# A change to a kernel

A Trainium2 kernel in raw Bass. Each change is traced through the code before it is run; then its result is given, and at the end why.

## The inputs

From the reference program:

~~~python
kernel_name = 'mk_seq_postln_d1_jaxref_r4_234f24'
~~~

The reference program's inputs, by name, type and shape:

~~~text
L0_attn_x: float32 [8, 512, 256]
L0_attn_Wq: float32 [256, 256]
L0_attn_Wk: float32 [256, 256]
L0_attn_Wv: float32 [256, 512]
L0_attn_Wg: float32 [256, 512]
L0_attn_Wo: float32 [512, 256]
L0_attn_gn_weight: float32 [128]
L0_ffn_w_gate: int32 [768, 256]
L0_ffn_w_up: int32 [768, 256]
L0_ffn_w_down: int32 [256, 768]
~~~

## The kernel

This version passes the check below. Parts that the changes do not touch are left out, as marked.

~~~python
from contextlib import ExitStack
import numpy as np
import concourse.bass as bass
from concourse import mybir
F32 = mybir.dt.float32
F32R = mybir.dt.float32r
I32 = mybir.dt.int32
ALU = mybir.AluOpType
ACT = mybir.ActivationFunctionType
P = 128
D = 256
KD = D // P
H = 4
DK = 64
DV = 128
V = H * DV
HID = 768
HB = HID // P
SEQ = 512
TS = SEQ // P
EPS = 1e-5
ROPE_BASE = 10000.0
SCALE = float(np.float32(1.0 / 127.0))
X1T_LAG, DOWN_LAG = 3, 6
WARM_UP = 8
FFN_LAG = 4
NATURAL = 2 * TS
FFN_PARTS = 6
def rope_tables():
# ... lines 30 to 40 left out
    for a in range(2):
        for e in range(2):
            rows = slice(a * DK + e * (DK // 2), a * DK + (e + 1) * (DK // 2))
# ... lines 44 to 48 left out
def build_block(nc, xT, x, w_proj, w_o, gn, w_ffn, rope, rope_by_row, out):
    tokens = x.shape[0]
    NT = tokens // P
# ... lines 52 to 54 left out
    with ExitStack() as ctx:
        def sb(name, shape, dt=F32):
            return ctx.enter_context(nc.sbuf_tensor(name, shape, dt))
        def bank(name):
            return ctx.enter_context(nc.psum_tensor(name, [P, 512], F32))
        def sem(name):
            return ctx.enter_context(nc.semaphore(name))
        NF = KD * 2 * HID + HB * D
        NFP = FFN_PARTS
        LINE = 16
        wp_hi = sb("wp_hi", [P, 3, KD, 512], F32R)
        wp_lo = sb("wp_lo", [P, 3, KD, 512], F32R)
        wo_hi = sb("wo_hi", [P, H, D], F32R)
        wo_lo = sb("wo_lo", [P, H, D], F32R)
# ... lines 69 to 73 left out
        wo_raw = sb("wo_raw", [P, H, D])
        wf_int = sb("wf_int", [P, NF], I32)
# ... lines 76 to 83 left out
        x_sb = sb("x_sb", [P, 4, D])
# ... lines 85 to 88 left out
        z1 = sb("z1", [P, D])
# ... lines 90 to 99 left out
        x1 = sb("x1", [P, 4, D])
        h_hi = sb("h_hi", [P, 2, HB, 2 * P], F32R)
        h_lo = sb("h_lo", [P, 2, HB, 2 * P], F32R)
        wf_hi = sb("wf_hi", [P, NF + 4 * LINE], F32R)
        wf_lo = sb("wf_lo", [P, NF + 4 * LINE], F32R)
        gn_sb = sb("gn_sb", [P, 1])
        eps = sb("eps", [P, H])
        half_neg = sb("half_neg", [P, H])
        silu_first = sb("silu_first", [P, 1])
        wide_rows = sb("wide_rows", [P, NFP])
        wide_parts = sb("wide_parts", [P, 1])
        wide_flag = sb("wide_flag", [P, 1], I32)
        ms = sb("ms", [P, 2, H])
        ms_eps = sb("ms_eps", [P, 2, H])
        rms = sb("rms", [P, 2, H])
        st1 = sb("st1", [P, 6])
        mv1 = sb("mv1", [P, 2])
# ... lines 117 to 127 stand in the diff
        def ffn_part(c):
            return slice(c * NF // NFP, (c + 1) * NF // NFP)
        def ffn_kept(c):
            shift = 3 * LINE if c * NF // NFP >= KD * 2 * HID else 0
            return slice(c * NF // NFP + shift, (c + 1) * NF // NFP + shift)
        def gate_up(w, k, kind, hb):
            at = (k * 2 + kind) * HID + hb * P
            return w[:, at:at + P]
        def down_w(w, hb):
            at = KD * 2 * HID + 3 * LINE + hb * D
            return w[:, at:at + D]
        b_rows = [bank("b_rows0"), bank("b_rows1")]
        b_turn = bank("b_turn")
        b_head = [bank("b_head0"), bank("b_head1")]
        b_state = bank("b_state")
        b_ffn = [bank("b_ffn0"), bank("b_ffn1")]
        wp_in = [sem(f"wp_in{c}") for c in range(3 * KD)]
        wo_in, gn_in = sem("wo_in"), sem("gn_in")
        wf_in = [sem(f"wf_in{c}") for c in range(NFP)]
        rope_in = [sem(f"rope_in{t}") for t in range(TS)]
        rope_q_in = [sem(f"rope_q_in{r}") for r in range(2)]
        xT_in = [sem(f"xT_in{r}") for r in range(2)]
        x_in = [sem(f"x_in{r}") for r in range(2)]
        ones_filled, consts = sem("ones_filled"), sem("consts")
        wp_high, wp_split = sem("wp_high"), sem("wp_split")
        wo_scaled, wo_high, wo_split = sem("wo_scaled"), sem("wo_high"), sem("wo_split")
        filled, wf_high, wf_split = sem("filled"), sem("wf_high"), sem("wf_split")
        low_squared, wide_summed, wide_known = sem("low_squared"), sem("wide_summed"), sem("wide_known")
        xT_high, xT_first, xT_split = sem("xT_high"), sem("xT_first"), sem("xT_split")
        qk_done, v_done, g_done = sem("qk_done"), sem("v_done"), sem("g_done")
        rot_parts, rotated = sem("rot_parts"), sem("rotated")
        k_parts, q_cosines = sem("k_parts"), sem("q_cosines")
        q_parts, q_rotated = sem("q_parts"), sem("q_rotated")
        q_first_done, q_first_copied, q_first_turned = sem("q_first_done"), sem("q_first_copied"), sem("q_first_turned")
        qkT_done, qkT_kept = sem("qkT_done"), sem("qkT_kept")
        v_copied, g_gated = sem("v_copied"), sem("g_gated")
        scores_done, masked = sem("scores_done"), sem("masked")
        o_done, state_done = sem("o_done"), sem("state_done")
        state_half, state_kept = sem("state_half"), sem("state_kept")
        squared, ms_ready, rms_ready, y_ready = sem("squared"), sem("ms_ready"), sem("rms_ready"), sem("y_ready")
        yT_done, yT_high, yT_split = sem("yT_done"), sem("yT_high"), sem("yT_split")
        wo_done, z1_ready, z1_stats, z1_moments = sem("wo_done"), sem("z1_ready"), sem("z1_stats"), sem("z1_moments")
        z1_var, z1_rstd, x1_ready = sem("z1_var"), sem("z1_rstd"), sem("x1_ready")
        x1T_done, x1T_high, x1T_split = sem("x1T_done"), sem("x1T_high"), sem("x1T_split")
        x1_kept = sem("x1_kept")
        ffn_done = [sem(f"ffn_done{j}") for j in range(3)]
        silu_done = [sem(f"silu_done{j}") for j in range(3)]
        h_ready = [sem(f"h_ready{j}") for j in range(3)]
        h_high = [sem(f"h_high{j}") for j in range(3)]
# ... lines 177 to 182 stand in the diff
        def half(h):
            return slice((h % 2) * DK, (h % 2 + 1) * DK)
        def head_bank(n, a):
            return b_ffn[a] if is_slot(n, 1) else b_head[a]
        def update_bank(s, t, j):
            return b_state[:, 0:2 * DV] if j == 0 else x1_bank(s, t)[:, 256:256 + 2 * DV]
        def scores_of(n, h):
            return head_bank(n, h % 2)[:, (h // 2) * P:(h // 2 + 1) * P]
        def o_of(n, h):
            return head_bank(n, h % 2)[:, 256 + (h // 2) * DV:256 + (h // 2 + 1) * DV]
        def exists(n, lo=0):
            return not isinstance(n, int) or lo <= n < NT
        def is_slot(s, n):
# ... lines 196 to 202 left out
        def row_bank(t, k):
            return b_rows[(5 * t + k) % 2]
        def x2_of(n, r):
            return v_sb[:, r, 0:D] if isinstance(n, int) and n >= NT - 2 else x2[:, r, :]
# ... lines 207 to 214 left out
        def has_q(s, t):
            return t % 2 == 0 or exists(s + 1)
        def qk_bank(s, t):
            return row_bank(t, 0 if natural(s) else 2)
        def v_bank(s, t):
            if not natural(s):
                return row_bank(t, 0)
            return b_ffn[1] if is_slot(s, 0) else row_bank(t, 1 if without_down(s) else 2)
        def g_bank(s, t):
            return b_ffn[0] if is_slot(s, 0) else row_bank(t, 3)
        def wo_bank(s, t):
            return b_rows[1] if is_slot(s, NT) else b_rows[0] if is_slot(s, NT + 1) else row_bank(t, 4)
        def down_bank(s, t):
# ... lines 228 to 233 stand in the diff
            for s in range(FIRST_LOOP * TS):
                slot(s, s // TS, s % TS, s + 2 < NT)
            with eng.Fori(FIRST_LOOP, NSEQ - 1) as q:
                for t in range(TS):
                    slot(TS * q + t, q, t, True)
            for s in range(NT - TS, NT):
                slot(s, s // TS, s % TS, s + 2 < NT)
            drain()
        def back(q, t, lag):
            d = t - lag
            return q + d // TS, d % TS
        block = ctx.enter_context(nc.Block())
        @block.sync
        def _(sp):
            def load_xT(pair, ring):
                sp.dma_start(xT_raw[:, ring], xT[bass.ds(pair * P, P), :].rearrange("p (k n) -> p k n", k=KD)).then_inc(xT_in[ring], 16)
            def load_x(pair, ring):
                rows = x[bass.ds(pair * 2 * P, 2 * P), :].rearrange("(a p) d -> p a d", p=P)
                sp.dma_start(x_sb[:, 2 * ring:2 * ring + 2, :], rows).then_inc(x_in[ring], 16)
# ... lines 253 to 262 left out
            sp.dma_start(wo_raw[:], w_o).then_inc(wo_in, 16)
# ... lines 264 to 277 left out
            def slot(s, q, t):
                ring = t // 2
                pair = 2 * q + t // 2 + 2
                if natural(s) and t % 2 == 1 and not is_slot(s, 1):
                    sp.wait_ge(xT_split, s + 1)
                    load_xT(pair, ring)
                if not natural(s) and t % 2 == 0 and (not isinstance(s, int) or 2 * pair < NT):
                    sp.wait_ge(xT_split, s + 2)
                    load_xT(pair, ring)
# ... lines 287 to 292 left out
                if exists(n):
                    tn = back(q, t, DOWN_LAG + 2)[1]
                    sp.wait_ge(x2_ready, n + 1)
                    if is_slot(n, NT - 1):
                        sp.dma_start(out[n * P:(n + 1) * P, 0:P], x2_of(n, tn % 2)[:, 0:P]).then_inc(stored[tn % 2], 16)
                    else:
                        sp.dma_start(out[bass.ds(n * P, P), :], x2_of(n, tn % 2)).then_inc(stored[tn % 2], 16)
            def drain():
                for s in range(NT, LAST):
                    slot(s, s // TS, s % TS)
                for r in range(2):
                    sp.wait_ge(stored[r], 16 * (NT // 2))
# ... lines 305 to 307 left out
        def _(pe):
# ... lines 309 to 317 left out
            row_stages = [(0, v_copied), (DOWN_LAG + 1, z2_ready), (0, rot_parts), (0, g_gated), (2, z1_ready)]
            first_row_stages = [row_stages[2], row_stages[1], row_stages[0], *row_stages[3:]]
            turn_stages = [(2, yT_split), (0, qkT_kept)]
            def split_product(dst, stat, mov, begun=False, more=False, last_waits=None):
                n = len(stat)
                for i in range(n):
                    (sh, sl), (mh, ml) = stat[i], mov[i]
                    passes = [(sh, mh), (sh, ml), (sl, mh)]
                    passes = [p for p in passes if p[0] is not None and p[1] is not None]
                    for j, (a, b) in enumerate(passes):
                        if last_waits and i == n - 1 and j == len(passes) - 1:
                            last_waits()
                        mm = pe.matmul(dst, a, b, start=(i == 0 and j == 0 and not begun),
                                       stop=(i == n - 1 and j == len(passes) - 1 and not more),
                                   skip_group_check=begun or more)
                return mm
            def projection_passes(dst, stat, mov, whole):
                passes = [(sh if st == 0 else sl, mh if mt == 0 else ml)
                          for (sh, sl), (mh, ml) in zip(stat, mov) for st, mt in ((0, 0), (0, 1), (1, 0))]
# ... lines 337 to 340 left out
                for c, cols in enumerate((slice(0, 256), slice(256, 512))):
                    for i in range(whole, n):
                        a, b = passes[i]
                        mm = pe.matmul(dst[:, cols], a, b[:, cols], start=c == 0 and i == 0, stop=i == n - 1,
                                       skip_group_check=True)
                return mm
            def turn_qk(s, q, t):
                if exists(s):
                    pe.wait_ge(rotated, s + 1)
                    wait_bank(s, 1, turn_stages)
                    for b in range(0 if natural(s) else 2, 4):
                        mm = pe.transpose(b_turn[:, b * P:(b + 1) * P], qk[:, t % 2, b * P:(b + 1) * P], ident[:])
                    mm.then_inc(qkT_done, 1)
            def project(s, q, t, c, done):
                if not exists(s):
                    return
                ring, at = (t // 2) % 2, (t % 2) * P
                stat = [(xT_hi[:, ring, k, at:at + P], xT_lo[:, ring, k, at:at + P]) for k in range(KD)]
                mov = [(wp_hi[:, c, k, :], wp_lo[:, c, k, :]) for k in range(KD)]
# ... lines 360 to 379 left out
                if is_slot(s, 0):
                    for k in range(KD):
                        pe.wait_ge(wp_high, KD * c + k + 1)
                        pe.matmul(dst[:], stat[k][0], mov[k][0], start=k == 0, stop=False, skip_group_check=True)
                        if c == 0 and k == 0:
                            pe.wait_ge(xT_first, 1)
                        pe.matmul(dst[:], stat[k][1], mov[k][0], start=False, stop=False, skip_group_check=True)
                        pe.wait_ge(wp_split, KD * c + k + 1)
                        mm = pe.matmul(dst[:], stat[k][0], mov[k][1], start=False, stop=k == KD - 1,
                                       skip_group_check=True)
                elif is_slot(s, 1) and c == 1:
                    split_product(dst[:], stat[:1], mov[:1], more=True)
                    turn_qk(0, 0, 0)
                    mm = split_product(dst[:], stat[1:], mov[1:], begun=True)
                elif is_slot(s, 1) or c == 2 and natural(s) and s <= FFN_LAG:
                    mm = split_product(dst[:], stat, mov)
                else:
                    mm = projection_passes(dst, stat, mov, (2, 0, 3)[c] if natural(s) else (None, 2, 3)[c])
                mm.then_inc(done, 1)
            def query_block(dst, pair, block, last_waits=None):
                stat = [(wp_hi[:, 0, k, block * P:(block + 1) * P], wp_lo[:, 0, k, block * P:(block + 1) * P])
                        for k in range(KD)]
                mov = [(xT_hi[:, pair, k, :], xT_lo[:, pair, k, :]) for k in range(KD)]
                return split_product(dst[:, 0:256], stat, mov, last_waits=last_waits)
            def keys_and_queries(s, q, t, last_waits=None):
                if not exists(s):
                    return
                ring, at = (t // 2) % 2, (t % 2) * P
# ... lines 408 to 410 left out
                stat = [(xT_hi[:, ring, k, at:at + P], xT_lo[:, ring, k, at:at + P]) for k in range(KD)]
                mov = [(wp_hi[:, 0, k, 256:512], wp_lo[:, 0, k, 256:512]) for k in range(KD)]
                only_k = not has_q(s, t)
                mm = split_product(dst[:, 256:512], stat, mov, last_waits=last_waits if only_k else None)
# ... lines 415 to 417 left out
                if is_slot(s, NATURAL):
                    pe.wait_ge(qkT_kept, s)
                    query_block(b_turn, 0, 0, last_waits).then_inc(q_first_done, 1)
# ... lines 421 to 477 left out
            def retain(s, q, t):
# ... lines 479 to 486 left out
                mm.then_inc(o_done, 1)
# ... lines 488 to 505 left out
            def turn_y(s, q, t):
                n = s - 2
                if exists(n):
# ... lines 509 to 512 left out
                    for h in range(H):
                        mm = pe.transpose(b_turn[:, h * P:(h + 1) * P], y[:, h * P:(h + 1) * P], ident[:])
                    mm.then_inc(yT_done, 1)
            def gate_up_block(s, q, t, j, wide, last_waits=None):
                if not ffn_slot(s):
                    return
                f, ring = s - FFN_LAG, ((t - FFN_LAG) // 2) % 2
                hb, dst = 3 * (t % 2) + j, b_ffn[(3 * t + j) % 2]
# ... lines 521 to 528 left out
                mov = [(x1T_hi[:, ring, k, :], x1T_lo[:, ring, k, :]) for k in range(KD)]
                for kind in range(2):
                    stat = [(gate_up(wf_hi, k, kind, hb), gate_up(wf_lo, k, kind, hb) if wide else None)
                            for k in range(KD)]
                    mm = split_product(dst[:, kind * 256:(kind + 1) * 256], stat, mov,
                                       last_waits=last_waits if kind == 1 else None)
                mm.then_inc(ffn_done[j], 1)
            def attention_out(s, q, t):
                n = s - 2
                if exists(n):
# ... lines 539 to 543 left out
                    elif is_slot(s, NT) or is_slot(s, NT + 1):
                        pe.wait_ge(z2_ready, s - DOWN_LAG)
                    else:
                        wait_bank(s, 4, first_row_stages if natural(s) else row_stages)
                    stat = [(yT_hi[:, h * P:(h + 1) * P], yT_lo[:, h * P:(h + 1) * P]) for h in range(H)]
                    mov = [(wo_hi[:, h, :], wo_lo[:, h, :]) for h in range(H)]
                    split_product(wo_bank(s, t)[:, 0:D], stat, mov).then_inc(wo_done, 1)
            def down(s, q, t, wide, parts=(0, 1, 2), free=None, last_waits=None):
                n = s - DOWN_LAG
                if not exists(n):
                    return
                ring, at = ((t - DOWN_LAG) // 2) % 2, (t % 2) * P
                if 0 in parts:
                    if free:
                        pe.wait_ge(*free)
                    else:
                        wait_bank(s + 1, 1, row_stages)
                for j in parts:
                    pe.wait_ge(h_split[j], s - FFN_LAG if t % 2 == 0 else s - FFN_LAG - 1)
                    stat = [(h_hi[:, ring, hb, at:at + P], h_lo[:, ring, hb, at:at + P]) for hb in (j, 3 + j)]
                    mov = [(down_w(wf_hi, hb), down_w(wf_lo, hb) if wide else None) for hb in (j, 3 + j)]
                    mm = split_product(down_bank(s, t)[:, 0:D], stat, mov, j > 0, j < 2,
# ... lines 566 to 571 stand in the diff
                pe.matmul(b_ffn[1][:, 0:NFP], ones[:], wide_rows[:], start=True, stop=True).then_inc(wide_summed, 1)
            def warm(n):
                for _ in range(n):
                    pe.matmul(b_state[:, 0:P], ones[:], ones[:], start=True, stop=True)
            def first_projection(s, q, t):
                if natural(s):
                    project(s, q, t, 0, qk_done)
                else:
                    project(s, q, t, 1, v_done)
            def to_projections(s, q, t, wide):
                q1, t1 = q, t - 1
                gate_up_block(s - 1, q1, t1, 1, wide)
                down(s - 1, q1, t1, wide)
                if natural(s) and not is_slot(s, FFN_LAG + 1):
# ... lines 586 to 617 left out
            def drain(wide):
# ... lines 619 to 623 left out
                down(*last, wide, (0,), free=(z1_ready, NT - 2))
                turn_qk(*last)
                down(*last, wide, (1,))
                gate_up_block(*last, 1, wide)
                down(*last, wide, (2,), last_waits=lambda: free_heads(*at(0)))
# ... lines 629 to 634 left out
                down(*at(0), wide, (0,), free=(g_gated, NT))
                gate_up_block(*at(0), 0, wide)
                down(*at(0), wide, (1,))
                gate_up_block(*at(0), 1, wide)
                down(*at(0), wide, (2,))
                turn_y(*at(1))
                down(*at(1), wide, (0,), free=(z1_ready, NT - 1))
# ... lines 642 to 644 left out
                gate_up_block(*at(1), 0, wide)
                down(*at(1), wide, (1,))
                gate_up_block(*at(1), 1, wide)
                gate_up_block(*at(1), 2, wide)
                turn_x1(*at(2))
                down(*at(1), wide, (2,))
                down(*at(2), wide, (0,), free=(z1_ready, NT))
                gate_up_block(*at(2), 0, wide)
                gate_up_block(*at(2), 1, wide)
                down(*at(2), wide, (1,))
                gate_up_block(*at(2), 2, wide)
                gate_up_block(*at(3), 0, wide)
                down(*at(2), wide, (2,))
                gate_up_block(*at(3), 1, wide)
# ... lines 659 to 665 stand in the diff
                with pe.Fori(FIRST_LOOP, NSEQ - 1) as q:
                    for t in range(TS):
                        slot(TS * q + t, q, t, wide)
                for s in range(NT - TS, NT):
                    slot(s, s // TS, s % TS, wide)
                drain(wide)
            pe.wait_ge(ones_filled, 1)
            warm(WARM_UP)
            pe.wait_ge(consts, 1)
            for s in range(FFN_LAG + 1):
                first_projection(s, s // TS, s % TS)
                to_projections(s, s // TS, s % TS, False)
                to_outputs(s, s // TS, s % TS)
# ... lines 679 to 689 left out
        def _(act):
            def split_xT(s, q, t):
                ring, at = t // 2, (t % 2) * P
                act.wait_ge(xT_in[ring], 16 * (q + 1))
                if exists(s - 4):
                    act.wait_ge(g_done, s - 3)
                act.copy(xT_hi[:, ring, :, at:at + P], xT_raw[:, ring, :, at:at + P]).then_inc(xT_high, 1)
            def keep_qk(s, q, t):
                n = s - 1
                if exists(n):
# ... lines 700 to 703 left out
                    act.copy(qkT[:, first:4], b_turn[:, first * P:512].rearrange("p (b n) -> p b n", n=P)).then_inc(
                        qkT_kept, 1)
            def turn_quarters(dst, src, a):
                low, high = slice(a * DK, a * DK + DK // 2), slice(a * DK + DK // 2, (a + 1) * DK)
# ... lines 708 to 718 left out
            def copy_first_q():
                act.wait_ge(q_first_done, 1)
                act.copy(q_first[:], b_turn[:, 0:256]).then_inc(q_first_copied, 1)
# ... lines 722 to 725 left out
            def keep_x1(s, q, t):
                n, tn = s - 4, back(q, t, 4)[1]
                if exists(n):
# ... lines 729 to 731 left out
                    if exists(n - 4):
                        act.wait_ge(z2_ready, n - 3)
                    act.copy(x1_late[:, tn, :], x1[:, tn, :]).then_inc(x1_kept, 1)
            def copy_v(s, q, t):
                if exists(s):
                    act.wait_ge(v_done, s + 1)
                    if exists(s - 2):
                        act.wait_ge(o_done, s - 1)
                        act.wait_ge(state_done, states_to(*back(q, t, 2)))
                    act.copy(v_sb[:, t % 2], v_bank(s, t)[:]).then_inc(v_copied, 1)
            def split_x1T(s, q, t):
                n = s - X1T_LAG
                if exists(n):
                    ring, at = ((t - 3) // 2) % 2, ((t - 3) % 2) * P
# ... lines 746 to 748 left out
                    act.copy(x1T_hi[:, ring, :, at:at + P],
# ... lines 750 to 756 left out
            def split_y(s, q, t):
                n = s - 2
                if exists(n):
# ... lines 760 to 762 left out
                    act.copy(yT_hi[:], b_turn[:]).then_inc(yT_high, 1)
            def mean_squares(s, q, t):
                n, tn = s - 1, back(q, t, 1)[1]
                if exists(n):
                    act.wait_ge(o_done, n + 1)
                    if exists(n - 2):
                        act.wait_ge(ms_ready, n - 1)
                    for h in range(H):
                        if h > 0 or exists(n - 1):
                            act.wait_ge(squared, 4 * n + h)
                        act.activation(sq[:], o_of(n, h), ACT.Square, scale=float(DV) ** -0.5,
                                       accum_out=ms[:, tn % 2, h:h + 1]).then_inc(squared, 1)
            def gate(s, t, j):
# ... lines 776 to 783 left out
                act.activation(act_g[:, u], b_ffn[u][:, 0:256], ACT.Silu, scale=SCALE).then_inc(silu_done[j], 1)
            def split_h(s, t, j):
                if not ffn_slot(s):
                    return
                hb, u, f = 3 * (t % 2) + j, (3 * t + j) % 2, s - FFN_LAG
# ... lines 789 to 791 left out
                act.copy(h_hi[:, ((t - FFN_LAG) // 2) % 2, hb], h_full[:, u]).then_inc(h_high[j], 1)
            def split_ffn(c):
                act.wait_ge(wf_in[c], 16)
                act.copy(wf_hi[:, ffn_kept(c)], wf_int[:, ffn_part(c)]).then_inc(wf_high, 1)
            def sum_low_ffn(c):
                act.wait_ge(wf_split, c + 1)
                act.activation(wf_int[:, ffn_part(c)].bitcast(F32), wf_lo[:, ffn_kept(c)].bitcast(F32), ACT.Square,
                               accum_out=wide_rows[:, c:c + 1]).then_inc(low_squared, 1)
            act.wait_ge(filled, 1)
            act.activation(silu_first[:], half_neg[:, 0:1], ACT.Silu)
# ... lines 802 to 911 left out
            def drain():
# ... lines 913 to 945 left out
                split_h(NT + 2, 2, 0)
                split_h(NT + 2, 2, 1)
                gate(NT + 2, 2, 2)
                gate(NT + 3, 3, 0)
                split_h(NT + 2, 2, 2)
                keep_x1(*at(2))
                split_h(NT + 3, 3, 0)
                keep_x1(*at(3))
                gate(NT + 3, 3, 1)
                gate(NT + 3, 3, 2)
                split_h(NT + 3, 3, 1)
                split_h(NT + 3, 3, 2)
                r = (NT - 1) % 2
# ... lines 959 to 965 stand in the diff
        @block.vector
        def _(dve):
            def split_w_proj(c, k):
                dve.wait_ge(wp_high, KD * c + k + 1)
                dve.tensor_tensor(wp_lo[:, c, k], wp_raw[:, c, k], wp_hi[:, c, k].bitcast(F32),
                                  ALU.subtract).then_inc(wp_split, 1)
            def halves(ap):
                return ap.rearrange("p (c e f) -> p c e f", e=2, f=DK // 2)
            def split_ffn(c):
                part, kept = ffn_part(c), ffn_kept(c)
                dve.wait_ge(wf_high, c + 1)
                dve.tensor_tensor(wf_lo[:, kept], wf_int[:, part], wf_hi[:, kept].bitcast(F32),
                                  ALU.subtract).then_inc(wf_split, 1)
            def split_wo():
                dve.wait_ge(wo_scaled, 1)
                dve.tensor_copy(wo_hi[:], wo_raw[:]).then_inc(wo_high, 1)
                dve.wait_ge(wo_high, 1)
                dve.tensor_tensor(wo_lo[:], wo_raw[:], wo_hi[:].bitcast(F32), ALU.subtract).then_inc(wo_split, 1)
            def tell_wide():
                dve.wait_ge(wide_summed, 1)
                dve.tensor_scalar(wide_rows[:], b_ffn[1][:, 0:NFP], 0.0, None, ALU.not_equal, ALU.add,
# ... lines 987 to 989 left out
            def moments_2(n, tn, waited=False):
                if exists(n):
                    if not waited:
                        dve.wait_ge(z2_stats, n + 1)
                    dve.bn_aggr(mv2[:, tn % 2], st2[:, tn % 2]).then_inc(z2_moments, 1)
            def rotate_cos(s, q, t):
                if exists(s):
# ... lines 997 to 1002 left out
                    dve.tensor_tensor(halves(rot_c[:]), halves(qk_bank(s, t)[:]), both, ALU.mult)
            def rotate_sin(s, q, t):
                if exists(s):
                    src, sin = halves(qk_bank(s, t)[:]), rope_sb[:, t, 1]
                    for e in range(2):
                        last = dve.tensor_tensor(halves(rot_s[:])[:, :, e], src[:, :, 1 - e], sin, ALU.mult)
                    last.then_inc(rot_parts, 1)
            def rotate(s, q, t):
                if exists(s):
                    dve.wait_ge(rot_parts, s + 1)
                    if exists(s - DOWN_LAG - 1):
                        dve.wait_ge(z2_stats, s - DOWN_LAG)
# ... lines 1015 to 1017 left out
                    for e, sign in ((0, ALU.subtract), (1, ALU.add)):
# ... lines 1019 to 1021 left out
            def rotate_k(s, q, t):
                if exists(s):
# ... lines 1024 to 1028 left out
                    dve.tensor_tensor(halves(rot_c[:, 256:512]), src,
                                      cos.unsqueeze(2).broadcast_to((P, H, 2, DK // 2)), ALU.mult)
                    for e in range(2):
                        last = dve.tensor_tensor(halves(rot_s[:, 256:512])[:, :, e], src[:, :, 1 - e], sin, ALU.mult)
                    last.then_inc(k_parts if has_q(s, t) else rot_parts, 1)
            def rotate_q(s, q, t):
                if exists(s) and has_q(s, t):
# ... lines 1036 to 1038 left out
                    dve.wait_ge(z2_stats, s - DOWN_LAG)
                    dve.tensor_tensor(rot_c[:, 0:256], qk_bank(s, t)[:, 0:256], rope_q[:, pair, block, 0],
                                      ALU.mult).then_inc(q_cosines, 1)
            def sum_k(s, q, t):
                if exists(s):
# ... lines 1044 to 1049 left out
                    for e, sign in ((0, ALU.subtract), (1, ALU.add)):
# ... lines 1051 to 1054 left out
            def finish_q(s, q, t):
                if not natural(s) and has_q(s, t):
                    pair, block = q_block(t)
                    dve.wait_ge(rot_parts, s + 1)
                    dve.tensor_tensor(rot_s[:, 0:256], q_turn[:], rope_q[:, pair, block, 1], ALU.mult).then_inc(
# ... lines 1060 to 1063 left out
                    dve.tensor_tensor(qT[:, pair, block], rot_c[:, 0:256], rot_s[:, 0:256], ALU.add).then_inc(
                        q_rotated, 1)
            def finish_first_q():
                dve.wait_ge(q_rotated, 1)
                dve.tensor_tensor(rot_c[:, 0:256], q_first[:], rope_q[:, 0, 0, 0], ALU.mult)
                dve.wait_ge(q_first_turned, 1)
                dve.tensor_tensor(rot_s[:, 0:256], q_first_turn[:], rope_q[:, 0, 0, 1], ALU.mult).then_inc(q_parts, 1)
                dve.wait_ge(q_parts, 2)
                dve.tensor_tensor(qT[:, 0, 0], rot_c[:, 0:256], rot_s[:, 0:256], ALU.add).then_inc(q_rotated, 1)
            def hidden(s, t, j):
# ... lines 1074 to 1079 left out
                if j == 2:
                    dve.wait_ge(h_split[0], f + 1)
                elif exists(f - 1):
                    dve.wait_ge(h_split[j + 1], f)
                dve.tensor_tensor(h_full[:, u], b_ffn[u][:, 256:512], act_g[:, u], ALU.mult).then_inc(h_ready[j], 1)
            def norm_1(s, q, t):
                n, tn = s - X1T_LAG, back(q, t, X1T_LAG)[1]
                if exists(n):
                    dve.wait_ge(z1_rstd, n + 1)
                    if exists(n - 4):
                        dve.wait_ge(x1_kept, n - 3)
                        dve.wait_ge(x1T_done, n - 3)
                    dve.tensor_scalar(x1[:, tn, :], z1[:], mv1[:, 0:1], rs1[:, 0:1], ALU.subtract,
                                      ALU.mult).then_inc(x1_ready, 1)
            def norm_2(s, q, t):
                n, (qn, tn) = s - DOWN_LAG - 1, back(q, t, DOWN_LAG + 1)
                r = tn % 2
                if exists(n):
                    dve.wait_ge(z2_rstd, n + 1)
                    if is_slot(n, NT - 2):
                        dve.wait_ge(o_done, NT)
                    elif exists(n - 2):
                        dve.wait_ge(stored[r], 16 * (2 * qn + tn // 2))
                    dve.tensor_scalar(x2_of(n, r), z2[:, r, :], mv2[:, r, 0:1], rs2[:, r, 0:1], ALU.subtract,
                                      ALU.mult).then_inc(x2_ready, 1)
            def mask(s, q, t):
                n = s - 1
                if exists(n):
# ... lines 1108 to 1110 left out
                    if exists(n - 1):
                        dve.wait_ge(o_done, n)
                    by_half = attn[:].rearrange("p (c a) n -> p a c n", a=2)
                    for a in range(2):
                        last = dve.tensor_tensor(by_half[:, a], head_bank(n, a)[:, 0:256].rearrange("p (c n) -> p c n", c=2),
                                                 causal[:].unsqueeze(1).broadcast_to((P, 2, P)), ALU.mult)
                    last.then_inc(masked, 1)
            def split_x1T(s, q, t):
                n = s - X1T_LAG
                if exists(n):
                    ring, at = ((t - 3) // 2) % 2, ((t - 3) % 2) * P
                    dve.wait_ge(x1T_high, n + 1)
                    dve.tensor_tensor(x1T_lo[:, ring, :, at:at + P],
                                      x1_bank(s, t)[:, 0:KD * P].rearrange("p (k n) -> p k n", k=KD),
                                      x1T_hi[:, ring, :, at:at + P].bitcast(F32), ALU.subtract).then_inc(x1T_split, 1)
            def split_y(s, q, t):
                n = s - 2
                if exists(n):
                    dve.wait_ge(yT_high, n + 1)
                    dve.tensor_tensor(yT_lo[:], b_turn[:], yT_hi[:].bitcast(F32), ALU.subtract).then_inc(yT_split, 1)
            def add_lower(s, q, t):
                n, (qn, tn) = s - 1, back(q, t, 1)
                if exists(n) and not is_slot(n, 1) and tn < TS - 1:
# ... lines 1134 to 1137 left out
                    else:
                        dve.tensor_tensor(flat, update_bank(s, t, 1), flat, ALU.add).then_inc(state_half, 1)
            def add_upper(s, q, t):
                n, (qn, tn) = s - 1, back(q, t, 1)
                if exists(n) and tn < TS - 1:
# ... lines 1143 to 1147 left out
                    dve.tensor_tensor(flat, update_bank(s, t, 0), flat, ALU.add).then_inc(state_kept, 1)
            def gated_output(s, q, t):
                n, tn = s - 1, back(q, t, 1)[1]
                if exists(n):
# ... lines 1152 to 1155 left out
                    for h in range(H):
                        cols = slice(h * DV, (h + 1) * DV)
                        last = dve.scalar_tensor_tensor(y[:, cols], o_of(n, h), rms[:, tn % 2, h:h + 1],
                                                        g_sb[:, tn % 2, cols], ALU.mult, ALU.mult)
                    last.then_inc(y_ready, 1)
            def residual_1(s, q, t):
                n, (qn, tn) = s - 2, back(q, t, 2)
                if exists(n):
# ... lines 1164 to 1167 left out
                    dve.tensor_tensor(z1[:], wo_bank(s, t)[:, 0:D], x_sb[:, tn, :], ALU.add).then_inc(z1_ready, 1)
                    dve.wait_ge(z1_ready, n + 1)
                    dve.bn_stats(st1[:], z1[:]).then_inc(z1_stats, 1)
            def moments_1(n, waited=False):
                if exists(n):
                    if not waited:
                        dve.wait_ge(z1_stats, n + 1)
                    dve.bn_aggr(mv1[:], st1[:]).then_inc(z1_moments, 1)
            def residual_2(s, q, t):
                n, tn = s - DOWN_LAG, back(q, t, DOWN_LAG)[1]
                if exists(n):
                    dve.wait_ge(down_done, n + 1)
                    dve.wait_ge(x1_kept, n + 1)
                    if exists(n - 2):
                        dve.wait_ge(x2_ready, n - 1)
                    dve.scalar_tensor_tensor(z2[:, tn % 2], down_bank(s, t)[:, 0:D], SCALE * SCALE, x1_late[:, tn, :],
                                             ALU.mult, ALU.add).then_inc(z2_ready, 1)
            def stats_2(s, q, t):
                n, tn = s - DOWN_LAG, back(q, t, DOWN_LAG)[1]
# ... lines 1187 to 1200 stand in the diff
                              ALU.subtract).then_inc(xT_first, 1)
            for c in range(3):
                for k in range(KD):
                    split_w_proj(c, k)
            def steady_slot(s, q, t):
                prev = (s - 1, *back(q, t, 1))
                norm_2(*prev)
                if is_slot(s, NATURAL + 1):
                    finish_first_q()
                norm_1(s, q, t)
                if not is_slot(s, NATURAL + 1):
                    finish_q(*prev)
                gated_output(*prev)
                hidden(s - 1, t - 1, 1)
                residual_2(*prev)
                stats_2(*prev)
# ... lines 1217 to 1220 left out
                moments_2(s - DOWN_LAG - 1, back(q, t, DOWN_LAG + 1)[1], waited=has_q(s, t))
# ... lines 1222 to 1287 left out
            def slot(s, q, t):
# ... lines 1289 to 1298 left out
                norm_2(*prev)
# ... lines 1300 to 1304 left out
                residual_2(*prev)
                stats_2(*prev)
                rotate(s, q, t)
                moments_2(s - DOWN_LAG - 1, back(q, t, DOWN_LAG + 1)[1], waited=True)
# ... lines 1309 to 1317 left out
            def drain():
# ... lines 1319 to 1325 left out
                residual_2(*last)
                hidden(NT - 1, TS - 1, 1)
                mask(*at(0))
                norm_2(*last)
# ... lines 1330 to 1334 left out
                stats_2(*last)
                gated_output(*at(0))
                hidden(NT, 0, 0)
                moments_2(NT - 7, 1)
                residual_2(*at(0))
                norm_1(*at(1))
                split_y(*at(1))
                stats_2(*at(0))
                hidden(NT, 0, 1)
                moments_2(NT - 6, 2)
# ... lines 1345 to 1350 left out
                norm_2(*at(0))
                hidden(NT + 1, 1, 1)
                split_x1T(*at(2))
                residual_2(*at(1))
                hidden(NT + 1, 1, 2)
                stats_2(*at(1))
                moments_2(NT - 5, 3)
                hidden(NT + 2, 2, 0)
                hidden(NT + 2, 2, 1)
                norm_2(*at(1))
                norm_2(*at(2))
                hidden(NT + 2, 2, 2)
                hidden(NT + 3, 3, 0)
                residual_2(*at(2))
                stats_2(*at(2))
                moments_2(NT - 4, 0)
                hidden(NT + 3, 3, 1)
                hidden(NT + 3, 3, 2)
                residual_2(*at(3))
                norm_2(*at(3))
                stats_2(*at(3))
# ... lines 1372 to 1382 stand in the diff
        def _(pool):
            pool.memset(ones[:], 1.0).then_inc(ones_filled, 1)
            pool.memset(eps[:], EPS)
            pool.memset(ident[:], 0.0)
            pool.memset(causal[:], 1.0)
            pool.memset(half_neg[:], -0.5).then_inc(filled, 1)
            pool.wait_ge(filled, 1)
            pool.affine_select(out=ident[:], in_=ident[:], compare_op=ALU.not_equal, fill=1.0, base=0,
                               pattern=[[-1, P]], channel_multiplier=1)
            pool.affine_select(out=causal[:], in_=causal[:], compare_op=ALU.is_ge, fill=0.0, base=0,
                               pattern=[[1, P]], channel_multiplier=-1).then_inc(consts, 1)
            def split_xT(s, q, t):
                ring, at = t // 2, (t % 2) * P
                if is_slot(s, 1):
                    pool.wait_ge(xT_first, 1)
                pool.wait_ge(xT_high, s + 1)
                pool.tensor_tensor(xT_lo[:, ring, :, at:at + P], xT_raw[:, ring, :, at:at + P],
                                   xT_hi[:, ring, :, at:at + P].bitcast(F32), ALU.subtract).then_inc(
                                       xT_split, 2 if is_slot(s, 1) else 1)
            def split_h(s, t, j):
                if not ffn_slot(s):
                    return
                u, hb = (3 * t + j) % 2, 3 * (t % 2) + j
                ring = ((t - FFN_LAG) // 2) % 2
                pool.wait_ge(h_high[j], s - FFN_LAG + 1)
                pool.tensor_tensor(h_lo[:, ring, hb], h_full[:, u], h_hi[:, ring, hb].bitcast(F32),
                                   ALU.subtract).then_inc(h_split[j], 1)
            def rms_norm(s, q, t):
                n, tn = s - 1, back(q, t, 1)[1]
                if exists(n):
# ... lines 1413 to 1415 left out
                    pool.tensor_tensor(ms_eps[:, tn % 2], ms[:, tn % 2], eps[:], ALU.add).then_inc(ms_ready, 1)
                    pool.wait_ge(ms_ready, n + 1)
                    pool.tensor_tensor(rms[:, tn % 2], ms_eps[:, tn % 2], half_neg[:], ALU.pow).then_inc(rms_ready, 1)
            def inv_std(n, moments, var, rstd, mv, ve, rs):
                if exists(n):
                    pool.wait_ge(moments, n + 1)
                    pool.tensor_tensor(ve, mv[:, 1:2], eps[:, 0:1], ALU.add).then_inc(var, 1)
                    pool.wait_ge(var, n + 1)
                    pool.tensor_tensor(rs, ve, half_neg[:, 0:1], ALU.pow).then_inc(rstd, 1)
            def inv_std_1(s, q, t):
                inv_std(s - 2, z1_moments, z1_var, z1_rstd, mv1[:], ve1[:], rs1[:])
            def inv_std_2(s, q, t):
                r = back(q, t, DOWN_LAG + 1)[1] % 2
                inv_std(s - DOWN_LAG - 1, z2_moments, z2_var, z2_rstd, mv2[:, r], ve2[:, r], rs2[:, r])
            def scale_wo():
                pool.wait_ge(wo_in, 16)
                pool.wait_ge(gn_in, 16)
                flat = wo_raw[:].rearrange("p h n -> p (h n)")
                pool.tensor_tensor(flat, flat, gn_sb[:, 0:1].broadcast_to((P, H * D)), ALU.mult).then_inc(wo_scaled, 1)
# ... lines 1435 to 1466 left out
            def drain():
# ... lines 1468 to 1478 left out
                split_h(NT, 0, 1)
                inv_std_1(*at(1))
                split_h(NT, 0, 2)
                split_h(NT + 1, 1, 0)
                inv_std_2(*at(1))
                split_h(NT + 1, 1, 1)
                split_h(NT + 1, 1, 2)
                inv_std_2(*at(2))
                split_h(NT + 2, 2, 0)
                split_h(NT + 2, 2, 1)
                split_h(NT + 2, 2, 2)
                split_h(NT + 3, 3, 0)
                inv_std_2(*at(3))
# ... lines 1492 to 1500 stand in the diff
    import concourse.bacc as bacc
    from concourse.bass_utils import run_bass_kernel_spmd
    def laid(a):
        return np.ascontiguousarray(np.asarray(a))
    x = laid(L0_attn_x).reshape(-1, D)
    rows = lambda w: w.reshape(-1, P, w.shape[1]).transpose(1, 0, 2)
    proj = np.concatenate([np.asarray(w) for w in (L0_attn_Wq, L0_attn_Wk, L0_attn_Wv, L0_attn_Wg)], 1)
    gate_up = np.concatenate([np.asarray(L0_ffn_w_gate).T, np.asarray(L0_ffn_w_up).T], 1)
    ffn = np.concatenate([rows(gate_up).reshape(P, KD * 2 * HID),
                          rows(np.asarray(L0_ffn_w_down).T).reshape(P, HB * D)], 1)
    rope, rope_by_row = rope_tables()
    arrays = {
        "in_xT": laid(x.reshape(-1, 2 * P, KD, P).transpose(0, 3, 2, 1)).reshape(-1, KD * 2 * P),
# ... lines 1514 to 1528 left out
~~~

## The check

Each version is built for the chip and then run in the instruction-level simulator with its race detector on. The run must end, and the outputs must be finite and agree with the reference within bounds. A version can fail by a data race, a semaphore race, a deadlock, NaN or inf, wrong values, a read of memory that it has not written, or a refusal by the build. The simulator fills memory that was never written with NaN and refuses most reads of bytes that still belong to an earlier tile. The race detector takes semaphore waits and drains, with what follows from them, as order. Queue order serves between TensorE's matmuls and transposes, except in the row-tile case below; on another engine it does not order a compute instruction's write after an earlier compute instruction's read, whatever the distance. It also counts as data races, when nothing orders them, two engines on one PSUM bank and 32-partition quadrant, reads included; two matmuls from different row tiles of one tiling mode into one bank and quadrant; and two Pool instructions in which different Q7 cores both read or both write the same 16 partitions, the cores being counted from each operand's start partition. A wait on an engine's compute instruction covers its earlier compute instructions. Most reads of SBUF or PSUM bytes last written under another tensor's name are refused, padding included.

## Change 1, to the kernel above

~~~diff
--- before.py
+++ after.py
@@ -117,11 +117,16 @@
         ve1 = sb("ve1", [P, 1])
         rs1 = sb("rs1", [P, 1])
         st2 = sb("st2", [P, 2, 6])
+        st_last = sb("st_last", [P, 2, 6])
+        mv_last = sb("mv_last", [P, 2])
+        ve_last = sb("ve_last", [P, 1])
+        rs_last = sb("rs_last", [P, 1])
         mv2 = sb("mv2", [P, 2, 2])
         ve2 = sb("ve2", [P, 2, 1])
         rs2 = sb("rs2", [P, 2, 1])
         wp_raw = wf_int[:, 0:3 * KD * 512].bitcast(F32).rearrange("p (c k n) -> p c k n", c=3, k=KD)
         z2 = wo_raw[:, 0:2, :]
+        z2_last = wo_raw[:, 2, :]
         act_g, h_full, x2, x1_late = (
             wf_int[:, c * 512:(c + n) * 512].bitcast(F32).rearrange("p (r n) -> p r n", r=rings)
             for c, n, rings in ((0, 1, 2), (1, 1, 2), (2, 1, 2), (3, 2, 4)))
@@ -177,6 +182,7 @@
         h_split = [sem(f"h_split{j}") for j in range(3)]
         down_done, z2_ready, z2_stats, z2_moments = sem("down_done"), sem("z2_ready"), sem("z2_stats"), sem("z2_moments")
         z2_var, z2_rstd, x2_ready = sem("z2_var"), sem("z2_rstd"), sem("x2_ready")
+        last_down, last_sums = sem("last_down"), sem("last_sums")
         last_centred, last_half, last_stored = sem("last_centred"), sem("last_half"), sem("last_stored")
         last_var, last_rstd = sem("last_var"), sem("last_rstd")
         stored = [sem(f"stored{r}") for r in range(2)]
@@ -228,6 +234,8 @@
             if isinstance(s, int) and s >= NT - 1:
                 return b_rows[(1, 0, 1, 0, 1, 0, 1)[s - NT + 1]]
             return row_bank(t + 1, 1)
+        def last_down_bank(c):
+            return (b_rows[1], b_turn)[c][:, 0:P]
         def x1_bank(s, t):
             return b_state if isinstance(s, int) and s >= NT else b_ffn[(3 * t) % 2]
         def walk_and_drain(eng, slot, drain):
@@ -566,6 +574,18 @@
                                        last_waits=last_waits if j == parts[-1] else None)
                 if 2 in parts:
                     mm.then_inc(down_done, 1)
+            def last_down_by_halves(wide):
+                ring, at = ((NT - 1) // 2) % 2, ((NT - 1) % 2) * P
+                for j in range(3):
+                    pe.wait_ge(h_split[j], NT)
+                order = (0, 3, 1, 4, 2, 5)
+                stat = [(h_hi[:, ring, hb, at:at + P], h_lo[:, ring, hb, at:at + P]) for hb in order]
+                for c in range(2):
+                    cols = slice(c * P, (c + 1) * P)
+                    mov = [(down_w(wf_hi, hb)[:, cols], down_w(wf_lo, hb)[:, cols] if wide else None) for hb in order]
+                    if c == 0:
+                        pe.wait_ge(z2_ready, NT - 2)
+                    split_product(last_down_bank(c), stat, mov).then_inc(last_down, 1)
             def sum_wide():
                 pe.wait_ge(low_squared, NFP)
                 pe.wait_ge(x1T_split, 1)
@@ -659,7 +679,7 @@
                 gate_up_block(*at(3), 2, wide)
                 down(*at(3), wide, (0, 1, 2), free=(z2_ready, NT - 4))
                 down(*at(4), wide, (0, 1, 2), free=(z2_ready, NT - 3))
-                down(*at(5), wide, (0, 1, 2), free=(z2_ready, NT - 2))
+                last_down_by_halves(wide)
             def rest(wide):
                 for s in range(FFN_LAG + 1, FIRST_LOOP * TS):
                     slot(s, s // TS, s % TS, wide)
@@ -959,7 +979,7 @@
                 act.wait_ge(last_centred, 1)
                 act.wait_ge(last_rstd, 1)
                 act.wait_ge(o_done, NT)
-                act.activation(x2_of(NT - 1, r)[:, P:D], z2[:, r, P:D], ACT.Copy, scale=rs2[:, r, 0:1]).then_inc(last_half, 1)
+                act.activation(x2_of(NT - 1, r)[:, P:D], z2_last[:, P:D], ACT.Copy, scale=rs_last[:]).then_inc(last_half, 1)
                 act.wait_ge(last_half, 1)
                 act.dma_start(out[(NT - 1) * P:NT * P, P:D], x2_of(NT - 1, r)[:, P:D]).then_inc(last_stored, 16)
             walk_and_drain(act, slot, drain)
@@ -1187,14 +1207,24 @@
                 if exists(n):
                     dve.wait_ge(z2_ready, n + 1)
                     dve.bn_stats(st2[:, tn % 2], z2[:, tn % 2]).then_inc(z2_stats, 1)
+            def sum_last_half(c):
+                tn, cols = (NT - 1) % TS, slice(c * P, (c + 1) * P)
+                dve.wait_ge(last_down, c + 1)
+                dve.wait_ge(x1_kept, NT)
+                dve.scalar_tensor_tensor(z2_last[:, cols], last_down_bank(c), SCALE * SCALE, x1_late[:, tn, cols],
+                                         ALU.mult, ALU.add).then_inc(last_sums, 1)
+                dve.wait_ge(last_sums, c + 1)
+                dve.bn_stats(st_last[:, c], z2_last[:, cols]).then_inc(z2_stats, 1)
             def finish_last():
-                r = (NT - 1) % 2
+                dve.wait_ge(z2_stats, NT + 1)
+                dve.bn_aggr(mv_last[:], st_last[:]).then_inc(z2_moments, 1)
                 dve.wait_ge(z2_moments, NT)
-                dve.tensor_tensor(ve2[:, r], mv2[:, r, 1:2], eps[:, 0:1], ALU.add).then_inc(last_var, 1)
-                dve.tensor_scalar(z2[:, r, P:D], z2[:, r, P:D], mv2[:, r, 0:1], None, ALU.subtract).then_inc(last_centred, 1)
+                dve.tensor_tensor(ve_last[:], mv_last[:, 1:2], eps[:, 0:1], ALU.add).then_inc(last_var, 1)
+                dve.tensor_scalar(z2_last[:, P:D], z2_last[:, P:D], mv_last[:, 0:1], None, ALU.subtract).then_inc(last_centred, 1)
+                dve.wait_ge(x2_ready, NT - 2)
                 norm_2(NT + 5, NSEQ, 5)
                 dve.wait_ge(last_rstd, 1)
-                dve.tensor_scalar(x2_of(NT - 1, r)[:, 0:P], z2[:, r, 0:P], mv2[:, r, 0:1], rs2[:, r, 0:1], ALU.subtract,
+                dve.tensor_scalar(x2_of(NT - 1, 1)[:, 0:P], z2_last[:, 0:P], mv_last[:, 0:1], rs_last[:], ALU.subtract,
                                   ALU.mult).then_inc(x2_ready, 1)
             dve.wait_ge(xT_high, 1)
             dve.tensor_tensor(xT_lo[:, 0, :, 0:P], xT_raw[:, 0, :, 0:P], xT_hi[:, 0, :, 0:P].bitcast(F32),
@@ -1372,11 +1402,9 @@
                 moments_2(NT - 3, 1)
                 residual_2(*at(4))
                 stats_2(*at(4))
-                norm_2(*at(4))
                 moments_2(NT - 2, 2)
-                residual_2(*at(5))
-                stats_2(*at(5))
-                moments_2(NT - 1, 3)
+                sum_last_half(0)
+                sum_last_half(1)
                 finish_last()
             walk_and_drain(dve, lambda s, q, t, ahead: slot(s, q, t), drain)
         @block.gpsimd
@@ -1492,9 +1520,13 @@
                 split_h(NT + 3, 3, 1)
                 split_h(NT + 3, 3, 2)
                 inv_std_2(*at(4))
+                pool.wait_ge(z2_rstd, NT - 2)
+                pool.wait_ge(stored[1], 16 * (NT // 2 - 2))
+                pool.tensor_scalar(x2_of(NT - 3, 1), z2[:, 1], mv2[:, 1, 0:1], rs2[:, 1, 0:1], ALU.subtract,
+                                   ALU.mult).then_inc(x2_ready, 1)
                 inv_std_2(*at(5))
                 pool.wait_ge(last_var, 1)
-                pool.tensor_tensor(rs2[:, (NT - 1) % 2], ve2[:, (NT - 1) % 2], half_neg[:, 0:1], ALU.pow).then_inc(last_rstd, 1)
+                pool.tensor_tensor(rs_last[:], ve_last[:], half_neg[:, 0:1], ALU.pow).then_inc(last_rstd, 1)
             walk_and_drain(pool, slot, drain)
 def kernel(L0_attn_x, L0_attn_Wq, L0_attn_Wk, L0_attn_Wv, L0_attn_Wg, L0_attn_Wo, L0_attn_gn_weight,
            L0_ffn_w_gate, L0_ffn_w_up, L0_ffn_w_down):
~~~

### Trace

1. The hunks in order:
 - New SBUF `st_last`, `mv_last`, `ve_last`, `rs_last`; `z2_last = wo_raw[:, 2, :]`.
 - New semaphores `last_down`, `last_sums`.
 - `last_down_bank`: `b_rows[1]` and `b_turn`, 128 columns each.
 - PE: `last_down_by_halves` is added and replaces `down(*at(5), ...)`.
 - ACT: the last activation reads `z2_last` and `rs_last`.
 - DVE: `sum_last_half` is added, `finish_last` uses the new buffers and waits on `x2_ready`. Its drain loses `norm_2(*at(4))`, `residual_2(*at(5))`, `stats_2(*at(5))`, `moments_2(NT - 1, 3)`.
 - Pool: it normalises tile NT-3 into `x2_of(NT - 3, 1)` and increments `x2_ready`. The last pow uses `ve_last`, `rs_last`.

2. Storage. Growth is 48+8+4+4 bytes per partition before padding, so no sum is formed. `z2_last` is written by name through `wo_raw`, the same tensor as `z2`. `wo_raw` slice 2 was last read by `split_wo`, which posts `wo_split` at start-up. Every tile's `attention_out` needs `wo_lo`, and `z2_last` is written after the last such tile, so any order that makes `wo_lo` safe for PE also covers that read. Two semaphores added to roughly 110 stay below the 256 on the core, of which some are reserved.

3. PE indices. The old call had t=5: ring `((5-6)//2)%2` = 1, at = P, wait `h_split[j] >= NT+5-5 = NT`. The new one has NT a multiple of 4, so `((NT-1)//2)%2` = 1 and at = P, with `wait_ge(h_split[j], NT)`. `split_h` on slot NT+3 posts exactly count NT. Block order 0,3,1,4,2,5 equals the old (j, 3+j). `down_w(...)[:, cols]` covers columns 0..127 then 128..255. For `wide` False the `None` passes are filtered. Each half is its own group with start on its first matmul, in its own bank.

4. Is `b_rows[1]` free? In the tuple, NT+3 has index 4, bank 1; NT+4 has index 5, bank 0. The last user of bank 1 is therefore tile NT-3. Its read by `residual_2(*at(3))` posts `z2_ready` = NT-2, which PE waits for. Closed. DVE may still be reading `b_rows[0]` for NT-2, another bank.

5. Is `b_turn` free, given that no further wait stands before the second half? Its last fill in the drain is `turn_y(*at(1))`, tile NT-1. ACT copies it to `yT_hi` (`yT_high`). DVE waits for that and reads it in `split_y(*at(1))`, which stands well before `residual_2(*at(3))` in the DVE drain. The wait on `z2_ready` NT-2 covers DVE's earlier instructions, and through `yT_high` the ACT read. `turn_x1` from slot NT on uses `b_state`. Closed. While PE fills `b_turn`, DVE reads half 0 in `b_rows[1]`: no shared bank.

6. `sum_last_half`. c=0 waits `last_down` 1, c=1 waits 2; both increments are PE matmuls, which complete in program order by the Trainium skill's "TensorE: Matmul & The Clock Gate". `x1_kept` NT comes from ACT `keep_x1(*at(3))`, tile NT-1, ring tn=3; DVE reads `x1_late[:, 3, cols]`. That `keep_x1` waits `z2_ready` n-3 = NT-4, met earlier. The STT has one PSUM and one SBUF tensor, legal for VectorE. `last_sums` c+1 orders the `bn_stats` read. Six statistics per half go to `st_last[:, c]`.

7. Counts for `z2_stats` and `z2_moments`. `stats_2(*at(4))` (n=NT-2) gives NT-1; the halves give NT and NT+1; `wait_ge(z2_stats, NT + 1)` matches. `bn_aggr` over [P, 2, 6] combines two equal 128-element groups. `moments_2(NT - 2, 2)` gives NT-1, which `inv_std_2(*at(5))` needs; the new aggregate gives NT, and `finish_last` waits NT. All increments are DVE's. `last_var` then leads Pool to `rs_last`, and `last_rstd` releases ACT and DVE. In-place centring of `z2_last[:, P:D]` follows the `z2_stats` wait, so the `bn_stats` read is covered. ACT waits `last_centred` and `last_rstd`. Closed.

8. Pool's normalisation. `at(4)` gives tn = (4-7)%4 = 1, so `inv_std_2(*at(4))` wrote `rs2[:, 1]` and posted `z2_rstd` NT-2; Pool waits for it. That wait on its own completion also meets the Q7 core warning of the Trainium skill's "GPSIMD Engine Reference"; all operands start at partition 0. `mv2[:, 1]` and `z2[:, 1]` were ordered by `z2_moments` NT-2. All operands are SBUF, pointer scalars both fp32. `x2_of(NT-3, 1)` is `x2[:, 1]`, as NT-3 < NT-2. Its former contents were tile NT-5, whose store is odd-tile number (NT-4)/2, so 16*(NT//2-2) matches; the old formula 16*(2*qn + tn//2) with qn=NSEQ-1, tn=1 gives the same number.

9. Does anything overwrite Pool's inputs? `z2[:, 1]`, `mv2[:, 1]`, `rs2[:, 1]` were reused by tile NT-1 before; now that tile uses `z2_last`, `mv_last`, `rs_last`. Tile NT-2 uses ring 0. Closed.

10. Can two engines' increments of `x2_ready` be confused? DVE's `norm_2(*at(3))` (n=NT-4) posts NT-3. Pool posts NT-2. Could Pool's arrive first and satisfy SP's wait for NT-3? Pool's increment follows `z2_moments` NT-2 from `moments_2(NT - 3, 1)`, which follows `norm_2(*at(3))` on DVE; the wait covers it. In the other direction `dve.wait_ge(x2_ready, NT - 2)` precedes `norm_2(NT + 5, NSEQ, 5)`, which posts NT-1; the last write posts NT. Closed both ways. `residual_2(*at(4))` waits NT-3, already DVE's own.

11. Waits removed with the old blocks. `norm_2(*at(4))` ordered nothing for tile NT-2 that is needed: `mv2[:, 0]` is rewritten after `residual_2(*at(4))` waited `x2_ready` NT-3, covering the read by `norm_2(*at(3))`. `st2[:, 0]` was last read by `moments_2(NT - 4, 0)`, covered by the `z2_rstd` wait in `norm_2(*at(3))`. Pool's rewrite of `rs2[:, 0]` follows `z2_moments` NT-1, after that norm. `down_done` and `z2_ready` now end at NT-1; no printed wait asks for NT.

12. Cycle check. Pool's `stored[1]` wait needs SP's store of NT-5, which needs `x2_ready` NT-4, posted by DVE before its last waits. DVE's `x2_ready` NT-2 needs Pool's new operation, which needs nothing of `finish_last`. Pool then does `inv_std_2(*at(5))`, then `last_var`, posted before the DVE wait. `norm_2(NT + 5, ...)` has tn=2, r=0, waits `z2_rstd` NT-1 and `o_done` NT; the latter frees `v_sb` ring 1 as well. SP's final `stored` counts stay NT/2 each. No cycle.

13. Weighing. No fault was found. The riskiest new access is the split increment of `x2_ready` by Pool, closed by `moments_2(NT - 3, 1)` standing after `norm_2(*at(3))` and by `dve.wait_ge(x2_ready, NT - 2)`. Second is PE's write of `b_turn`, closed by `pe.wait_ge(z2_ready, NT - 2)`. Left-out lines leave a small remainder of doubt. The forecast is a pass.

Verdict before the run: it passes the check (chance of passing: 87 in 100).

### Result

The version passed the check.

## Why change 1 passed

A near version failed with a data race:

~~~text
RaceCondition: Single-core race (core 0)
WRITE(wf_int) without proper synchronization with prior op READ(wf_int) that updates stored1 to 224, but this WRITE only waited on stored1 >= 208. The prior op is SDMA packets on HWDGE queue of SP (qSPDynamicHW) engines 0,1,2,3,4,5,6,7,8,9,10,11,12,13,14,15 (#79 on engine 0).
Prior Instruction I-231 :  SP DMACopy wait:S[x2_ready]>=28 out=[dt.float32@out_0_set+884736:[[256, 128], [1, 256]]] in=[dt.float32@wf_int_set+1280:[[4608, 128], [1, 256]]] queue=qSPDynamicHW mode=Copy oob_is_err=True cce_op=AluOpType.bypass single_packet=False ant_dge_precooked=True  update:S[stored1]+=16
[cut]
~~~

From that version to this one:

~~~diff
--- before.py
+++ after.py
@@ -1522,5 +1522,5 @@
                 inv_std_2(*at(4))
                 pool.wait_ge(z2_rstd, NT - 2)
-                pool.wait_ge(o_done, NT)
+                pool.wait_ge(stored[1], 16 * (NT // 2 - 2))
                 pool.tensor_scalar(x2_of(NT - 3, 1), z2[:, 1], mv2[:, 1, 0:1], rs2[:, 1, 0:1], ALU.subtract,
                                    ALU.mult).then_inc(x2_ready, 1)
~~~

The easiest place to break is the new Pool write into `x2_of(NT - 3, 1)`. That is `x2[:, 1]`, a slice of `wf_int` that tile NT-5 filled and that SP stores to `out`. The line that keeps it right is `pool.wait_ge(stored[1], 16 * (NT // 2 - 2))`.

The near version waited `o_done` there, which says nothing about a store. Its message names the SP DMA with `x2_ready >= 28`, reading `wf_int_set+1280` (1024 + 256, ring 1) to `out_0_set+884736`, which is 27 * 128 * 256. So the tile is 27 and NT is 32. That store raises `stored1` to 224, the fourteenth odd tile, and 16 * (16 - 2) = 224. The 208 the write had is likely inherited from DVE's `norm_2` for tile 27, 16 * (2*6 + 1). The part of the message shown does not name the write; the one line that differs stands directly before Pool's `tensor_scalar`, the only printed write to `x2[:, 1]` that follows it.

The rule comes from the message and the Trainium skill's DMA page: only the full completion count says the DMA is done with the bytes. Before the change, `norm_2(*at(4))` on DVE held the same wait, 16 * (2*7 + 0) = 224. The change removed it from DVE, so Pool has to carry it. On a chip, the near version could overwrite rows still being stored; not run.

The trace in hindsight. The forecast was right. Step 8 decided it: it named tile NT-5's store as the earlier reader, and (NT-4)/2 = 14 gives 224, equal to the message's count. Step 10 closes the other risk, `x2_ready` raised by two engines. Step 2 (PE's wait on `wo_split`), step 5 (the destination of `turn_x1`, inferred from `x1_bank`) and the claim of step 11 about printed waits rest partly on left-out lines. The pass settles these for the checker only.

To carry over. When a write to a ring buffer moves to another engine, carry over the wait on the DMA that still reads that slot, with its count recomputed for the tile last stored there; a wait on an unrelated compute semaphore does not replace it.
